# Start-up rescheduling: constants, first layer-norm tiles, weight folding and the first weight's maximum search

A Trainium2 kernel in raw Bass, reviewed for correctness before it was run.

## The reference

~~~python
import numpy as np
import jax
import jax.numpy as jnp
def _softmax(x, axis=-1):
    return jax.nn.softmax(x, axis=axis)
def _gelu(x):
    return jax.nn.gelu(x, approximate=True)
def _silu(x):
    return jax.nn.silu(x)
def _sigmoid(x):
    return jax.nn.sigmoid(x)
def _layernorm(x, axis=-1, eps=1e-05):
    m = jnp.mean(x, axis=axis, keepdims=True)
    v = jnp.var(x, axis=axis, keepdims=True)
    return (x - m) / jnp.sqrt(v + eps)
def _scatter_add(tgt, idx, src, axis=0):
    return tgt.at[idx].add(src)
def _segment_sum(src, seg, n):
    return jax.ops.segment_sum(src, seg, n)
kernel_name = 'mk_prb_d1_jaxref_r8_0d6f52'
def setup_inputs(seed: int=0):
    np.random.seed(seed)
    _w = jnp.asarray
    def _L0_attn_setup():
        import jax, jax.numpy as jnp
        import numpy as np
        DIM_IN, DIM_K, DIM_V, N_QUERY = (128, 128, 128, 8)
        def _kaiming_uniform(key, shape):
            fan_in = shape[-2] if len(shape) > 1 else shape[-1]
            gain = 1.0 / np.sqrt(3.0)
            bound = gain * np.sqrt(3.0 / fan_in)
            return jax.random.uniform(key, shape, jnp.float32, -bound, bound)
        key = jax.random.key(seed)
        kx, kq, kk, kv, ko = jax.random.split(key, 5)
        x = jax.random.normal(kx, (4, 256, DIM_IN), dtype=jnp.float32)
        proj_q = _kaiming_uniform(kq, (N_QUERY, DIM_IN, DIM_K))
        proj_k = _kaiming_uniform(kk, (DIM_IN, DIM_K))
        proj_v = _kaiming_uniform(kv, (DIM_IN, DIM_V))
        proj_o = _kaiming_uniform(ko, (N_QUERY, DIM_IN, DIM_V))
        return {'x': x, 'proj_q': proj_q, 'proj_k': proj_k, 'proj_v': proj_v, 'proj_o': proj_o}
    _L0_attn_in = _L0_attn_setup()
    def _L0_ffn_setup():
        import jax, jax.numpy as jnp
        import numpy as np
        A, M, H = (4, 128, 128)
        E, N = (8, 512)
        key = jax.random.key(seed)
        kx, k1, k2 = jax.random.split(key, 3)
        x = jax.random.normal(kx, (A, M, H), dtype=jnp.float32)
        w1 = jax.random.normal(k1, (E, H, N), dtype=jnp.float32) * 0.02
        w2 = jax.random.normal(k2, (E, N, H), dtype=jnp.float32) * 0.02
        return {'x': x, 'w1': w1, 'w2': w2}
    _L0_ffn_in = _L0_ffn_setup()
    _d = {'L0_attn_x': _L0_attn_in['x'], 'L0_attn_proj_q': _L0_attn_in['proj_q'], 'L0_attn_proj_k': _L0_attn_in['proj_k'], 'L0_attn_proj_v': _L0_attn_in['proj_v'], 'L0_attn_proj_o': _L0_attn_in['proj_o'], 'L0_ffn_w1': _L0_ffn_in['w1'], 'L0_ffn_w2': _L0_ffn_in['w2']}
    _x0 = _d['L0_attn_x']
    _d['L0_attn_x'] = jax.random.normal(jax.random.fold_in(jax.random.key(seed), 1), (8, 1024, 128), dtype=_x0.dtype)
    del _x0
    return _d
def reference(L0_attn_x, L0_attn_proj_q, L0_attn_proj_k, L0_attn_proj_v, L0_attn_proj_o, L0_ffn_w1, L0_ffn_w2):
    def _L0_attn_ref(x, proj_q, proj_k, proj_v, proj_o):
        import jax, jax.numpy as jnp
        import numpy as np
        DIM_IN, DIM_K, DIM_V, N_QUERY = (128, 128, 128, 8)
        def _kaiming_uniform(key, shape):
            fan_in = shape[-2] if len(shape) > 1 else shape[-1]
            gain = 1.0 / np.sqrt(3.0)
            bound = gain * np.sqrt(3.0 / fan_in)
            return jax.random.uniform(key, shape, jnp.float32, -bound, bound)
        Q = jnp.einsum('bnd,hdk->bhnk', x, proj_q)
        K = jnp.einsum('bmd,dk->bmk', x, proj_k)
        V = jnp.einsum('bmd,dv->bmv', x, proj_v)
        logits = jnp.einsum('bhnk,bmk->bhnm', Q, K)
        weights = jax.nn.softmax(logits, axis=-1)
        O = jnp.einsum('bhnm,bmv->bhnv', weights, V)
        Y = jnp.einsum('bhnv,hdv->bnd', O, proj_o)
        return Y
    def _L0_ffn_ref(x, w1, w2):
        import jax, jax.numpy as jnp
        import numpy as np
        A, M, H = (4, 128, 128)
        E, N = (8, 512)
        mid = jnp.einsum('amh,ehn->aemn', x, w1)
        out = jnp.einsum('aemn,enh->amh', mid, w2)
        return out
    x = L0_attn_x
    xn = _layernorm(x, axis=-1)
    x = x + _L0_attn_ref(xn, L0_attn_proj_q, L0_attn_proj_k, L0_attn_proj_v, L0_attn_proj_o) + _L0_ffn_ref(xn, L0_ffn_w1, L0_ffn_w2)
    return x
_drawn_inputs = setup_inputs
def setup_inputs(seed=0):
    import zlib
    import numpy as np
    out = dict(_drawn_inputs(seed))
    spreads = {}
    factors = {}
    for name, (base, spread) in spreads.items():
        noise = np.random.default_rng([zlib.crc32(name.encode()), seed]).standard_normal(out[name].shape)
        drawn = base * np.exp(spread * noise) if base else spread * noise
        out[name] = jnp.asarray(drawn.astype(out[name].dtype))
    for name, factor in factors.items():
        out[name] = (out[name] * factor).astype(out[name].dtype)
    return out
~~~

## The kernel before

This version passed the check below.

Parts that the change does not touch are left out, as marked.

~~~python
import math
import concourse.bass as bass
from concourse import mybir
from contextlib import ExitStack
F32, F16, U32 = mybir.dt.float32, mybir.dt.float16, mybir.dt.uint32
ALU = mybir.AluOpType
ACT = mybir.ActivationFunctionType
AX_X, AX_XY = mybir.AxisListType.X, mybir.AxisListType.XY
P = 128
EPS = 1e-5
TINY = 2.0 ** -100
EXPONENT = 0x7F800000
LOG_BOOST = math.log(16.0)
def attention_ffn(nc, x, wq, wk, wv, wo, w1, w2, out):
    B, N, D = x.shape
    H = wq.shape[0]
    E, _, M = w1.shape
    assert D == P and N == 1024 and H == 8 and M == 512
    NT = N // P
    HT = NT // 2
    TILES = B * NT
    PAIRS = B * H
    BLOCKS = 2 * PAIRS
    UNITS = 4 * BLOCKS
    PERIODS = UNITS + 9
    MC = M // P
    YW = P + 2
    BANK = 512
    SB = 6
    PR = 4
    RING = 12
    KEEP = 3 * NT
    AHEAD = NT + 2
    FIRST_TILES = ((0, HT), (HT, HT), (NT, AHEAD - NT))
# ... lines 35 to 37 left out
    with ctx:
        def sb(name, shape, dt):
            return ctx.enter_context(nc.sbuf_tensor(name, shape, dt))
        def pb(name, shape, dt=F32):
            return ctx.enter_context(nc.psum_tensor(name, shape, dt))
        def sem(name):
            return ctx.enter_context(nc.semaphore(name))
# ... lines 45 to 53 left out
        minus_half = sb("minus_half", [P, AHEAD], F32)
        a_hi = sb("a_hi", [P, H, P], F16)
        a_lo = sb("a_lo", [P, H, P], F16)
        c_hi = sb("c_hi", [P, H, YW], F16)
        c_lo = sb("c_lo", [P, H, YW], F16)
        c32 = sb("c32", [P, H * P], F32)
        f32w = sb("f32w", [P, D], F32)
        f_hi = sb("f_hi", [P, D], F16)
        f_lo = sb("f_lo", [P, D], F16)
        amax = sb("amax", [P, 3], F32)
        amax_one = sb("amax_one", [1, 3], F32)
        ones_row = sb("ones_row", [1, P], F32)
        amax_floor = sb("amax_floor", [P, 3], F32)
        scale = sb("scale", [P, 3], F32)
        inv_scale = sb("inv_scale", [P, 3], F32)
        ident = sb("ident", [P, P], F32)
        ident16 = sb("ident16", [P, P], F16)
        centre = sb("centre", [P, P], F32)
        g_hi = sb("g_hi", [P, 2, BANK], F16)
        g_lo = sb("g_lo", [P, 2, BANK], F16)
        key_max = sb("key_max", [P, 2, P], F16)
        minus_max = sb("minus_max", [P, 2, P], F16)
        pr32 = sb("pr32", [P, PR, N], F32)
        pr_hi = sb("pr_hi", [P, RING, N], F16)
        pr_lo = sb("pr_lo", [P, RING, N], F16)
        t_hi = sb("t_hi", [P, BANK], F16)
        t_lo = sb("t_lo", [P, BANK], F16)
        recip = sb("recip", [P, 2, 2], F32)
        y_tmp = sb("y_tmp", [P, 2, 2, D], F32)
# ... lines 83 to 86 left out
        wkv = sb("wkv", [P, 2, P], F32)
        wkvT = sb("wkvT", [P, 2 * P], F32)
        wq_first = sb("wq_first", [P, H], F32)
        boost = sb("boost", [P, 1], F32)
        wq_sb = pr32[:, 0, :].rearrange("p (h k) -> p h k", h=H)
        wo_sb = pr32[:, 1, :].rearrange("p (h k) -> p h k", h=H)
        wqT = pr32[:, 2, :].rearrange("p (h d) -> p h d", h=H)
        woT = pr32[:, 3, :]
        s_ps = pb("s_ps", [P, SB * BANK])
        t_ps = pb("t_ps", [P, 2 * BANK])
        q_in, o_in, kv_in = sem("q_in"), sem("o_in"), sem("kv_in")
        x_in = [sem("x_in%d" % n) for n in range(5)]
        w1_in, w2_in = sem("w1_in"), sem("w2_in")
        consts, slot_set = sem("consts"), sem("slot_set")
        transposed, evacuated, kv_ready, folded, c_copied = (
            sem(n) for n in ("transposed", "evacuated", "kv_ready", "folded", "c_copied"))
        wq_first_ready = sem("wq_first_ready")
        amax_ready, amax_rowed, amax_found, amax_spread, scales_a, scales, hi_ready, weights_ready = (
            sem(n) for n in ("amax_ready", "amax_rowed", "amax_found", "amax_spread", "scales_a", "scales", "hi_ready",
                             "weights_ready"))
        ln_stats, ln_mean, ln_var, ln_rstd, ln_xn32, ln_hi, xn_ready = (
            sem(n) for n in ("ln_stats", "ln_mean", "ln_var", "ln_rstd", "ln_xn32", "ln_hi", "xn_ready"))
        xT_ps, xT_ready = sem("xT_ps"), sem("xT_ready")
        g_ps, g_hi_ready, g_lo_ready = sem("g_ps"), sem("g_hi_ready"), sem("g_lo_ready")
        high_done, keys_max, turned, max_found, rowed, bias_ready = (
            sem(n) for n in ("high_done", "keys_max", "turned", "max_found", "rowed", "bias_ready"))
        scores_ready, exp_done, p_hi_ready, p_lo_ready = (
            sem(n) for n in ("scores_ready", "exp_done", "p_hi_ready", "p_lo_ready"))
        pv_done, t_hi_ready, t_lo_ready = sem("pv_done"), sem("t_hi_ready"), sem("t_lo_ready")
        y_ps, y_recip, y_scaled, y_added = sem("y_ps"), sem("y_recip"), sem("y_scaled"), sem("y_added")
        ffn_ps, ffn_scaled, ffn_added = sem("ffn_ps"), sem("ffn_scaled"), sem("ffn_added")
        w1_turned, w1_evacuated, f_ps, f_copied = (
            sem(n) for n in ("w1_turned", "w1_evacuated", "f_ps", "f_copied"))
        stored = sem("stored")
        block = ctx.enter_context(nc.Block())
        def x_hi(tile, count=1):
# ... lines 123 to 129 left out
        def head(k):
            return (k // 2) % H
        def bank(u, half):
            at = (2 * u + half) % SB
            return s_ps[:, at * BANK:(at + 1) * BANK]
# ... lines 135 to 137 left out
        a_ps = s_ps[:, 4 * BANK:6 * BANK]
        def c_ps(half):
            return s_ps[:, (2 + half) * BANK:(3 + half) * BANK]
        def first_turned(first):
# ... lines 142 to 144 left out
        def sum_bank(k):
            return t_ps[:, (k % 2) * BANK:(k % 2 + 1) * BANK]
        W1_BANK, FOLD_BANK = 0, 1
        FOLDS = {4: 0, 5: 1}
        def turn_bank(n):
            return sum_bank(FOLD_BANK) if n < 4 else sum_bank(summing(n) + 1)
        def maxima_turned(u):
            if u % 4 == 2:
                return bank(u + 1, 1)[:, 0:P // 2].bitcast(F16)
            return turn_bank(u)[:, 0:P // 2].bitcast(F16)
        def maxima_row(u):
            return turn_bank(u + 1)[:, 2 * P:3 * P]
        def ffn_tile(n):
            pair, at = divmod(n, 8)
            late = pair - (PAIRS - NT)
            if at == 4:
                tile = pair - 2 if late < 0 else PAIRS - NT - 1 + 2 * late
            elif at == 0 and late >= 0:
                tile = PAIRS - NT - 2 + 2 * late
            else:
                return None
            return tile if 0 <= tile < TILES else None
        def turn_tile(n):
            pair, at = divmod(n, 8)
            if n == 4:
                return NT
            return pair + NT if at == 0 and pair >= 1 and pair + NT < TILES else None
        def ln_slot(tile):
            return AHEAD + tile % 2
        def ln_tile(pair):
            return pair + AHEAD if 0 <= pair and pair + AHEAD < TILES else None
        def projected(k):
            return bank(4 * (k - 1) + 2, 1) if k >= 1 else sum_bank(0)
        def head_part(k, g):
            return bank(4 * k + 12 + g, 1)
        SPREAD = {5: 1, 9: 2}
        def amax_row(n):
            return bank(0, 0)[0:1, 0:P] if n is None else bank(n + 1, 0)[0:1, 0:P]
        def amax_spread_ps(n):
            return bank(0, 1)[:, 0:1] if n is None else bank(n + 2, 0)[:, 0:1]
        def ffn_part(n):
            return bank(n + 1, 0)[:, 0:D]
        F_CENTRED = 7
        def turned_part(n):
            return bank(n + 1, 0)[:, 0:P].bitcast(F16)
        @block.sync
        def _(sp):
            sp.dma_start(wkv[:, 0, :], wk).then_inc(kv_in, 16)
            sp.dma_start(wkv[:, 1, :], wv).then_inc(kv_in, 16)
            sp.dma_start(xacc[:, 0:HT, :], x_tiles[:, 0:HT, :]).then_inc(x_in[0], 16)
            sp.dma_start(xacc[:, HT:NT, :], x_tiles[:, HT:NT, :]).then_inc(x_in[1], 16)
            sp.dma_start(wo_sb, wo.rearrange("h d v -> d h v")).then_inc(o_in, 16)
            sp.dma_start(xacc[:, NT:AHEAD, :], x_tiles[:, NT:AHEAD, :]).then_inc(x_in[2], 16)
# ... lines 198 to 201 left out
            for b in range(B):
                for half in range(2):
                    k = 2 * (b * H + H - 1) + half
                    first = query_tile(k)
                    sp.wait_ge(ffn_added, first + HT)
                    sp.wait_ge(y_added, 2 * k + 2)
                    sp.dma_start(out_tiles[:, first:first + HT, :], xacc[:, first:first + HT, :]).then_inc(stored, 16)
            sp.wait_ge(stored, 16 * 2 * B)
        @block.gpsimd
        def _(pool):
            pool.memset(ident[:, :], 0.0).then_inc(consts, 1)
            pool.memset(minus_half[:, :], -0.5).then_inc(consts, 1)
            pool.wait_ge(consts, 1)
            pool.affine_select(out=ident[:, :], in_=ident[:, :], compare_op=ALU.not_equal, fill=1.0,
                               base=0, pattern=[[-1, P]], channel_multiplier=1).then_inc(consts, 1)
            pool.wait_ge(consts, 3)
            pool.tensor_copy(centre[:, :], ident[:, :]).then_inc(consts, 1)
            pool.wait_ge(consts, 5)
            pool.memset(centre[0:1, :], -1.0).then_inc(consts, 1)
            pool.wait_ge(consts, 6)
            pool.memset(centre[0:1, 0:1], 0.0).then_inc(consts, 1)
            def first_rstd(g):
                first, count = FIRST_TILES[g]
                pool.wait_ge(ln_var, g + 1)
                pool.tensor_tensor(rstd[:, first:first + count], var_eps[:, first:first + count],
                                   minus_half[:, 0:count], ALU.pow).then_inc(ln_rstd, count)
            def xn_low(tile, row, tiles):
                pool.wait_ge(ln_hi, tile + tiles)
                if tile:
                    pool.wait_ge(xn_ready, tile)
                at = tile % KEEP
                pool.tensor_tensor(xn_lo[:, at:at + tiles, 1:D], xn32[:, row:row + tiles, 1:D],
                                   xn_hi[:, at:at + tiles, 1:D], ALU.subtract).then_inc(xn_ready, tiles)
            first_rstd(0)
            first_rstd(1)
            xn_low(0, 0, HT)
            xn_low(HT, HT, HT)
            first_rstd(2)
            def normalise_next(tile):
                pool.wait_ge(ln_rstd, tile + 1)
                pool.wait_ge(ln_hi, tile)
                pool.wait_ge(xn_ready, tile)
                slot = ln_slot(tile)
                pool.tensor_scalar(xn32[:, 0, 1:D], xacc[:, tile, 1:D], mean_var[:, slot, 0:1],
                                   rstd[:, slot:slot + 1], ALU.subtract, ALU.mult).then_inc(ln_xn32, 1)
            def p_low(u):
                pool.wait_ge(p_hi_ready, u + 1)
# ... lines 249 to 258 left out
                pool.tensor_tensor(acc, acc, y_tmp[:, g, :, :], ALU.add).then_inc(y_added, 1)
            def add_ffn(tile, head_adds):
                acc = xacc[:, tile, :]
                pool.wait_ge(y_added, head_adds)
                pool.wait_ge(ffn_scaled, tile + 1)
                pool.tensor_tensor(acc, acc, ffn_tmp[:, :], ALU.add).then_inc(ffn_added, 1)
            head_adds = ffn_adds = 0
            for n in range(PERIODS + 1):
                k, at = divmod(n, 4)
                if n == 2:
                    xn_low(NT, NT, AHEAD - NT)
                if 1 <= n < UNITS:
                    p_low(n - 1)
                if at == 0 and 0 <= k - 3 < BLOCKS:
                    add_head(k - 3, 0, ffn_adds)
                    head_adds += 1
                if (tile := ffn_tile(n)) is not None:
                    add_ffn(tile, head_adds)
                    ffn_adds += 1
                if at == 1 and 0 <= k - 3 < BLOCKS - 1:
                    add_head(k - 3, 1, ffn_adds)
                    head_adds += 1
                if (tile := ln_tile(n // 8 - 1)) is not None:
                    if n % 8 == 0:
                        slot = ln_slot(tile)
                        pool.wait_ge(ln_var, tile - AHEAD + len(FIRST_TILES) + 1)
                        pool.tensor_tensor(rstd[:, slot:slot + 1], var_eps[:, slot:slot + 1], minus_half[:, 0:1], ALU.pow)\
                            .then_inc(ln_rstd, 1)
                    if n % 8 == 1:
                        normalise_next(tile)
                    if n % 8 == 4:
                        xn_low(tile, 0, 1)
        @block.scalar
        def _(act):
            act.dma_start(wq_sb, wq.rearrange("h d k -> d h k")).then_inc(q_in, 16)
            act.wait_ge(consts, 3)
            act.activation(ident16[:, :], ident[:, :], ACT.Copy).then_inc(consts, 1)
            def split_high(tile, row, tiles):
                act.wait_ge(ln_xn32, tile + tiles)
                if tile > NT:
                    act.wait_ge(ln_hi, tile)
                at = tile % KEEP
                act.activation(xn_hi[:, at:at + tiles, 1:D], xn32[:, row:row + tiles, 1:D], ACT.Copy)\
                   .then_inc(ln_hi, tiles)
            def empty_w1(e):
                act.wait_ge(w1_turned, e + 1)
                act.activation(w1T[:, e, :], sum_bank(W1_BANK), ACT.Copy).then_inc(w1_evacuated, 1)
            def high_of_a(first, count):
                heads = a_ps.rearrange("p (h k) -> p h k", h=H)[:, first:first + count, :]
                act.activation(a_hi[:, first:first + count, :], heads, ACT.Copy, scale=inv_scale[:, 0:1])\
                   .then_inc(hi_ready, 1)
            def empty_c(half):
                act.wait_ge(folded, half + 2)
                act.activation(c32[:, half * BANK:(half + 1) * BANK], c_ps(half), ACT.Copy).then_inc(c_copied, 1)
            split_high(0, 0, HT)
            split_high(HT, HT, HT)
            act.wait_ge(transposed, 3)
            act.activation(woT, s_ps[:, N:2 * N], ACT.Copy).then_inc(evacuated, 1)
            act.wait_ge(scales, 1)
            high_of_a(0, 1)
            def g_high(k):
                act.wait_ge(g_ps, k + 1)
                act.activation(g_hi[:, k % 2, :], projected(k), ACT.Copy).then_inc(g_hi_ready, 1)
            def exponentials(u):
                act.wait_ge(scores_ready, u + 1)
                if u >= PR:
                    act.wait_ge(p_lo_ready, u - PR + 1)
                act.activation(pr32[:, u % PR, :], both_banks(u), ACT.Exp, bias=boost[:, 0:1], scale=scale[:, 0:1])\
                   .then_inc(exp_done, 1)
            def p_high(u):
                act.wait_ge(exp_done, u + 1)
                if u >= RING:
                    act.wait_ge(pv_done, (u - RING) // 4 + 1)
                act.activation(pr_hi[:, u % RING, :], pr32[:, u % PR, :], ACT.Copy).then_inc(p_hi_ready, 1)
            def t_high(k):
                act.wait_ge(pv_done, k + 1)
                if k >= 1:
                    act.wait_ge(y_ps, 2 * k)
                act.activation(t_hi[:, :], sum_bank(k), ACT.Copy).then_inc(t_hi_ready, 1)
            g_high(0)
            empty_c(0)
            high_of_a(1, H - 1)
            empty_c(1)
            for n in range(PERIODS):
# ... lines 343 to 353 left out
                if at != 1 and 1 <= n <= UNITS:
                    p_high(n - 1)
                if n % 8 == 4 and (tile := ln_tile(n // 8 - 1)) is not None:
                    split_high(tile, 0, 1)
                if n == 7:
                    act.wait_ge(scales, 2)
                    act.activation(c_hi[:, :, 0:P], c32[:, :].rearrange("p (h k) -> p h k", h=H), ACT.Copy,
                                   scale=inv_scale[:, 1:2]).then_inc(hi_ready, 1)
        @block.tensor
        def _(pe):
            def three_pass(dst, lhs_hi, lhs_lo, rhs_hi, rhs_lo, start=True, stop=True):
                pe.matmul(dst, lhs_hi, rhs_hi, start=start, stop=False)
                pe.matmul(dst, lhs_hi, rhs_lo, start=False, stop=False)
                return pe.matmul(dst, lhs_lo, rhs_hi, start=False, stop=stop)
            def keep_going(count):
                for n in range(count):
                    pe.matmul(sum_bank(0).rearrange("p (n c) -> p n c", c=P), ident16[:, :],
                              ident16[:, :].unsqueeze(1).to_broadcast([P, 4, P]), start=True, stop=True)
            pe.wait_ge(consts, 7)
            keep_going(6)
            pe.wait_ge(kv_in, 32)
            for n in range(2):
                last = pe.matmul(t_ps[:, n * P:(n + 1) * P], wkv[:, n, :], centre[:, :], start=True, stop=True)
            last.then_inc(transposed, 1)
            pe.wait_ge(q_in, 16)
            for h in range(H):
                last = pe.transpose(s_ps[:, h * P:(h + 1) * P], wq_sb[:, h, :], ident[:, :])
            last.then_inc(transposed, 1)
            pe.wait_ge(kv_ready, 1)
            keep_going(5)
            pe.wait_ge(evacuated, 1)
            for h in range(H):
                last = pe.matmul(a_ps[:, h * P:(h + 1) * P], wqT[:, h, :], wkvT[:, 0:P], start=True, stop=True)
            last.then_inc(folded, 1)
            pe.wait_ge(o_in, 16)
            for h in range(H):
                last = pe.transpose(s_ps[:, N + h * P:N + (h + 1) * P], wo_sb[:, h, :], ident[:, :])
            last.then_inc(transposed, 1)
            def fold_c(half):
                pe.wait_ge(evacuated, 2)
                if half == 1:
                    pe.wait_ge(xT_ready, NT)
                pe.matmul(c_ps(half), wkvT[:, P:2 * P], woT[:, half * BANK:(half + 1) * BANK], start=True, stop=True)\
                  .then_inc(folded, 1)
            def turn_tiles(first):
                pe.wait_ge(xn_ready, first + HT)
                if first:
                    pe.wait_ge(evacuated, 2)
                for t in range(first, first + HT):
                    at = (t - first) * 2 * P
                    pe.transpose(first_turned(first)[:, at:at + P], xn_hi[:, t, :], ident16[:, :])
                    last = pe.transpose(first_turned(first)[:, at + P:at + 2 * P], xn_lo[:, t, :], ident16[:, :])
                last.then_inc(xT_ps, 1)
            def row_of_amax(weight, n):
                pe.wait_ge(amax_ready, weight + 1)
                pe.matmul(amax_row(n), amax[:, weight:weight + 1], ident[:, :], start=True, stop=True)\
                  .then_inc(amax_rowed, 1)
            def spread_amax(weight, n):
                pe.wait_ge(amax_found, weight + 1)
                pe.matmul(amax_spread_ps(n), ones_row[0:1, :], amax_one[0:1, weight:weight + 1], start=True, stop=True)\
                  .then_inc(amax_spread, 1)
            def turn_w1(e):
                if e == 0:
                    pe.wait_ge(w1_in, 16)
                    pe.wait_ge(g_lo_ready, 1)
                else:
                    pe.wait_ge(w1_evacuated, e)
                for c in range(MC):
                    last = pe.transpose(sum_bank(W1_BANK)[:, c * P:(c + 1) * P], w1_sb[:, e, c * P:(c + 1) * P], ident[:, :])
                last.then_inc(w1_turned, 1)
            def project(k):
                tile = query_tile(k)
                pe.wait_ge(xT_ready, tile + HT)
                three_pass(projected(k), a_hi[:, head(k), :], a_lo[:, head(k), :], x_hi(tile, HT), x_lo(tile, HT))\
                    .then_inc(g_ps, 1)
            def high_pass(u, half):
                k, j = divmod(u, 4)
                if half == 0:
                    if j == 0:
                        pe.wait_ge(g_hi_ready, k + 1)
# ... lines 434 to 464 left out
                if half == 1:
                    last.then_inc(high_done, 1)
            def low_passes(u):
                k, j = divmod(u, 4)
# ... lines 469 to 471 left out
                for t in range(NT):
# ... lines 473 to 475 left out
                    last = pe.matmul(dst, x_lo(batch_tile(k) + t), g_hi[:, k % 2, j * P:(j + 1) * P],
                                     start=False, stop=True, skip_group_check=True)
                last.then_inc(scores_ready, 1)
            def turn_keys_max(u):
                pe.wait_ge(keys_max, u + 1)
# ... lines 481 to 484 left out
                if u == 4:
                    pe.wait_ge(w1_evacuated, E)
                pe.transpose(maxima_turned(u), key_max[:, u % 2, :], ident16[:, :]).then_inc(turned, 1)
            def max_to_row(u):
                pe.wait_ge(max_found, u + 1)
# ... lines 490 to 514 left out
            def fold_ffn(e):
# ... lines 516 to 523 left out
                if e == E - 1:
                    last.then_inc(f_ps, 1)
            def chunk(n, place, first=True, rest=True):
                if n < 4 and rest:
                    turn_w1(2 * n + place)
# ... lines 529 to 536 left out
            def head_out(k, g):
                c_h, c_l = c_hi[:, head(k), :], c_lo[:, head(k), :]
                dst = head_part(k, g)
                for q in range(2):
                    cols = slice((2 * g + q) * P, (2 * g + q + 1) * P)
                    last = three_pass(dst[:, q * 256:q * 256 + YW], t_hi[:, cols], t_lo[:, cols], c_h, c_l)
                last.then_inc(y_ps, 1)
            def small_products(n):
                k, at = divmod(n, 4)
# ... lines 546 to 549 left out
                if n == F_CENTRED:
                    pe.wait_ge(f_copied, 1)
                    pe.matmul(ffn_part(n), centre[:, :], f32w[:, :], start=True, stop=True).then_inc(f_ps, 1)
                if n in SPREAD:
                    row_of_amax(SPREAD[n], n)
# ... lines 555 to 558 left out
                if at == 3 and 0 <= k - 2 < BLOCKS:
# ... lines 560 to 564 left out
                    head_out(k - 2, 0)
                if (tile := ffn_tile(n)) is not None:
                    pe.wait_ge(weights_ready, 4)
                    three_pass(ffn_part(n), x_hi(tile), x_lo(tile), f_hi[:, :], f_lo[:, :]).then_inc(ffn_ps, 1)
                if (tile := turn_tile(n)) is not None:
                    pe.wait_ge(xn_ready, tile + 1)
                    pe.transpose(turned_part(n)[:, 0:P], xn_hi[:, tile % KEEP, :], ident16[:, :])
                    pe.transpose(turned_part(n)[:, P:2 * P], xn_lo[:, tile % KEEP, :], ident16[:, :]).then_inc(xT_ps, 1)
                if at == 0 and 0 <= k - 3 < BLOCKS:
                    head_out(k - 3, 1)
            keep_going(8)
            row_of_amax(0, None)
            turn_tiles(0)
            spread_amax(0, None)
            keep_going(5)
            pe.wait_ge(weights_ready, 1)
            project(0)
            turn_tiles(HT)
            fold_c(0)
            for n in range(PERIODS):
                at = n % 4
                if n < UNITS:
                    high_pass(n, 0)
                if 1 <= n <= UNITS and at != 3:
                    max_to_row(n - 1)
                if n < UNITS:
                    high_pass(n, 1)
                if 1 <= n <= UNITS and at == 3:
                    max_to_row(n - 1)
                if n == 0:
                    fold_c(1)
                chunk(n, 0)
                small_products(n)
                if 1 <= n <= UNITS:
                    low_passes(n - 1)
                if at == 2:
                    chunk(n, 1, rest=False)
                if n < UNITS:
                    turn_keys_max(n)
                chunk(n, 1, first=at != 2)
        @block.vector
        def _(dve):
            dve.memset(xn_hi[:, :, 0:1], 1.0).then_inc(slot_set, 1)
            dve.memset(xn_lo[:, :, 0:1], 0.0).then_inc(slot_set, 1)
            dve.memset(boost[:, :], LOG_BOOST).then_inc(slot_set, 1)
            dve.memset(c_hi[:, :, P:YW], 0.0).then_inc(slot_set, 1)
            dve.memset(c_lo[:, :, P:YW], 0.0).then_inc(slot_set, 1)
            dve.memset(minus_max[:, :, :], 0.0).then_inc(slot_set, 1)
            dve.wait_ge(slot_set, 6)
            dve.memset(c_hi[0:1, :, P:P + 1], 1.0).then_inc(slot_set, 1)
            dve.memset(ones_row[:, :], 1.0).then_inc(slot_set, 1)
            dve.wait_ge(slot_set, 8)
            def tile_mean(slot):
                dve.bn_aggr(mean_var[:, slot, :], stats[:, slot, :]).then_inc(ln_mean, 1)
            def normalise(tile, slot, row):
                dve.tensor_scalar(xn32[:, row, 1:D], xacc[:, tile, 1:D], mean_var[:, slot, 0:1],
                                  rstd[:, slot:slot + 1], ALU.subtract, ALU.mult).then_inc(ln_xn32, 1)
            def split_high(tile, row, tiles):
                dve.wait_ge(ln_xn32, tile + tiles)
                dve.wait_ge(ln_hi, tile)
                at = tile % KEEP
                dve.tensor_copy(xn_hi[:, at:at + tiles, 1:D], xn32[:, row:row + tiles, 1:D]).then_inc(ln_hi, tiles)
            def find_amax(n, source):
                dve.tensor_reduce(amax[:, n:n + 1], source, AX_X, ALU.max, apply_absolute_value=True)\
                   .then_inc(amax_ready, 1)
            def reduce_amax(weight, n):
                dve.wait_ge(amax_rowed, weight + 1)
                dve.tensor_reduce(amax_one[0:1, weight:weight + 1], amax_row(n), AX_X, ALU.max).then_inc(amax_found, 1)
            def power_of_two(weight, n):
                dve.wait_ge(amax_spread, weight + 1)
                dve.tensor_scalar_max(amax_floor[:, weight:weight + 1], amax_spread_ps(n), TINY).then_inc(scales_a, 1)
                dve.wait_ge(scales_a, 2 * weight + 1)
                dve.tensor_scalar(scale[:, weight:weight + 1].bitcast(U32), amax_floor[:, weight:weight + 1].bitcast(U32),
                                  EXPONENT, None, ALU.bitwise_and).then_inc(scales_a, 1)
                dve.wait_ge(scales_a, 2 * weight + 2)
                dve.reciprocal(inv_scale[:, weight:weight + 1], scale[:, weight:weight + 1]).then_inc(scales, 1)
                dve.wait_ge(scales, weight + 1)
            def low_of_a(first, count):
                heads = a_ps.rearrange("p (h k) -> p h k", h=H)[:, first:first + count, :]
                dve.wait_ge(hi_ready, 1 if first == 0 else 2)
                dve.scalar_tensor_tensor(out=a_lo[:, first:first + count, :], in0=heads, scalar=inv_scale[:, 0:1],
                                         in1=a_hi[:, first:first + count, :], op0=ALU.mult, op1=ALU.subtract)\
                   .then_inc(weights_ready, 1)
            dve.wait_ge(transposed, 1)
            dve.tensor_copy(wkvT[:, :], t_ps[:, 0:2 * P]).then_inc(kv_ready, 1)
            def tile_stats(g):
                first, count = FIRST_TILES[g]
                dve.wait_ge(x_in[g], 16)
                for t in range(first, first + count):
                    dve.bn_stats(stats[:, t, :], xacc[:, t, :]).then_inc(ln_stats, 1)
            def tile_means(g):
                first, count = FIRST_TILES[g]
                for t in range(first, first + count):
                    dve.wait_ge(ln_stats, t + 1)
                    tile_mean(t)
                dve.wait_ge(ln_mean, first + count)
                dve.tensor_scalar_add(var_eps[:, first:first + count], mean_var[:, first:first + count, 1], EPS)\
                   .then_inc(ln_var, 1)
            def normalise_first(g, begin=0, end=HT):
                first, count = FIRST_TILES[g]
                dve.wait_ge(ln_rstd, first + count)
                for t in range(first + begin, first + min(end, count)):
                    normalise(t, t, t)
            def copy_first(first):
                dve.wait_ge(xT_ps, first // HT + 1)
                dve.tensor_copy(xT[:, :, first * P:(first + HT) * P].rearrange("p k (t c) -> p k t c", c=P),
                                first_turned(first).rearrange("p (t k c) -> p k t c", k=2, c=P)).then_inc(xT_ready, HT)
            tile_stats(0)
            wq_turned = s_ps[:, 0:N].rearrange("p (h d) -> p h d", h=H)
            dve.wait_ge(transposed, 2)
            dve.tensor_copy(wq_first[:, :], wq_turned[:, :, 0]).then_inc(wq_first_ready, 1)
            dve.wait_ge(wq_first_ready, 1)
            dve.tensor_tensor(wqT, wq_turned, wq_first[:, :].unsqueeze(2).to_broadcast([P, H, P]), ALU.subtract)\
               .then_inc(evacuated, 1)
            tile_means(0)
            tile_stats(1)
            tile_means(1)
            normalise_first(0)
            dve.wait_ge(folded, 1)
            find_amax(0, a_ps)
            normalise_first(1, 0, 2)
            reduce_amax(0, None)
            normalise_first(1, 2, 4)
            power_of_two(0, None)
            copy_first(0)
            low_of_a(0, 1)
            tile_stats(2)
            tile_means(2)
            copy_first(HT)
            def g_low(k):
                dve.wait_ge(g_hi_ready, k + 1)
                dve.tensor_tensor(g_lo[:, k % 2, :], projected(k), g_hi[:, k % 2, :], ALU.subtract).then_inc(g_lo_ready, 1)
            def max_of_keys(u):
                dve.wait_ge(high_done, u + 1)
                dve.tensor_reduce(key_max[:, u % 2, :], both_banks(u).rearrange("p (t q) -> p q t", q=P),
                                  AX_X, ALU.max).then_inc(keys_max, 1)
            def find_max(u):
                dve.wait_ge(turned, u + 1)
                dve.tensor_reduce(minus_max[:, u % 2, 0:1], maxima_turned(u), AX_X, ALU.max, negate=True)\
                   .then_inc(max_found, 1)
            def place_bias(u):
# ... lines 706 to 729 left out
            def scale_ffn(n, tile):
                dve.wait_ge(ffn_ps, tile + 1)
                if tile >= 1:
                    dve.wait_ge(ffn_added, tile)
                dve.tensor_scalar(ffn_tmp[:, :], ffn_part(n), scale[:, 2:3], None, ALU.mult).then_inc(ffn_scaled, 1)
            def copy_turned(n, tile):
                at = (tile % KEEP) * P
# ... lines 737 to 739 left out
            def between_maxima(n):
# ... lines 741 to 765 left out
                if n == 10:
                    dve.tensor_scalar(f_hi[:, :], f32w[:, :], inv_scale[:, 2:3], None, ALU.mult).then_inc(hi_ready, 1)
            def before_bias(n):
                pair, at = divmod(n, 8)
                if at == 0 and (tile := ln_tile(pair)) is not None:
                    if pair == 0:
                        dve.wait_ge(x_in[3], 16)
                    if tile == 2 * NT:
                        dve.wait_ge(x_in[4], 16)
                    dve.bn_stats(stats[:, ln_slot(tile), :], xacc[:, tile, :]).then_inc(ln_stats, 1)
                if at == 1 and (tile := ln_tile(pair)) is not None:
                    dve.wait_ge(ln_stats, tile + 1)
                    dve.wait_ge(ln_xn32, tile - 1)
                    tile_mean(ln_slot(tile))
                if at == 3 and (tile := ln_tile(pair)) is not None:
                    dve.wait_ge(ln_mean, tile + 1)
                    slot = ln_slot(tile)
                    dve.tensor_scalar_add(var_eps[:, slot:slot + 1], mean_var[:, slot, 1:2], EPS).then_inc(ln_var, 1)
                if n < 4:
                    dve.wait_ge(w1_turned, 2 * n + 2)
                    dve.tensor_copy(w1T[:, 2 * n + 1, :], sum_bank(W1_BANK)).then_inc(w1_evacuated, 1)
                if n == 0:
                    normalise_first(2)
                if n == 1:
                    split_high(NT, NT, AHEAD - NT)
                if n == 4:
                    dve.wait_ge(c_copied, 2)
                    find_amax(1, c32[:, :])
                if n == 8:
                    dve.wait_ge(f_copied, 2)
                    find_amax(2, f32w[:, :])
                if n == 8:
                    dve.wait_ge(hi_ready, 3)
# ... lines 799 to 823 left out
_INS = ['L0_attn_x', 'L0_attn_proj_q', 'L0_attn_proj_k', 'L0_attn_proj_v', 'L0_attn_proj_o', 'L0_ffn_w1', 'L0_ffn_w2']
def kernel(**inputs):
# ... lines 826 to 831 left out
    for name in _INS:
        a = _np.ascontiguousarray(inputs[name])
        arrays[f"in_{name}_dram"] = a
        args.append(nc.dram_tensor(f"in_{name}_dram", a.shape, _mybir.dt.from_np(a.dtype), kind="ExternalInput").ap())
    shape = inputs['L0_attn_x'].shape
    args.append(nc.dram_tensor("out_0_dram", shape, _mybir.dt.float32, kind="ExternalOutput").ap())
# ... lines 838 to 841 left out
~~~

## The change

The change shortens the path to the first attention scores. The tensor engine starts its warm-up matmuls as soon as `ident16` exists. The maximum over the folded query/key weight is taken in two halves, so the first half overlaps the second half's matmuls. Work not needed yet moves out of the prologue: `fold_c(0)` goes behind the first high pass. The statistics, rstd, normalisation and turning of tiles 8 and 9 are spread over the early periods.

~~~diff
--- before.py
+++ after.py
@@ -59,9 +59,9 @@
         c32 = sb("c32", [P, H * P], F32)
         f32w = sb("f32w", [P, D], F32)
         f_hi = sb("f_hi", [P, D], F16)
         f_lo = sb("f_lo", [P, D], F16)
-        amax = sb("amax", [P, 3], F32)
+        amax = sb("amax", [P, 4], F32)
         amax_one = sb("amax_one", [1, 3], F32)
         ones_row = sb("ones_row", [1, P], F32)
         amax_floor = sb("amax_floor", [P, 3], F32)
         scale = sb("scale", [P, 3], F32)
@@ -96,9 +96,9 @@
         t_ps = pb("t_ps", [P, 2 * BANK])
         q_in, o_in, kv_in = sem("q_in"), sem("o_in"), sem("kv_in")
         x_in = [sem("x_in%d" % n) for n in range(5)]
         w1_in, w2_in = sem("w1_in"), sem("w2_in")
-        consts, slot_set = sem("consts"), sem("slot_set")
+        consts, rounded, slot_set = sem("consts"), sem("rounded"), sem("slot_set")
         transposed, evacuated, kv_ready, folded, c_copied = (
             sem(n) for n in ("transposed", "evacuated", "kv_ready", "folded", "c_copied"))
         wq_first_ready = sem("wq_first_ready")
         amax_ready, amax_rowed, amax_found, amax_spread, scales_a, scales, hi_ready, weights_ready = (
@@ -165,9 +165,9 @@
                 return None
             return tile if 0 <= tile < TILES else None
         def turn_tile(n):
             pair, at = divmod(n, 8)
-            if n == 4:
+            if n == 12:
                 return NT
             return pair + NT if at == 0 and pair >= 1 and pair + NT < TILES else None
         def ln_slot(tile):
             return AHEAD + tile % 2
@@ -178,9 +178,9 @@
         def head_part(k, g):
             return bank(4 * k + 12 + g, 1)
         SPREAD = {5: 1, 9: 2}
         def amax_row(n):
-            return bank(0, 0)[0:1, 0:P] if n is None else bank(n + 1, 0)[0:1, 0:P]
+            return bank(0, 0)[0:1, 0:2 * P] if n is None else bank(n + 1, 0)[0:1, 0:P]
         def amax_spread_ps(n):
             return bank(0, 1)[:, 0:1] if n is None else bank(n + 2, 0)[:, 0:1]
         def ffn_part(n):
             return bank(n + 1, 0)[:, 0:D]
@@ -215,11 +215,11 @@
             pool.affine_select(out=ident[:, :], in_=ident[:, :], compare_op=ALU.not_equal, fill=1.0,
                                base=0, pattern=[[-1, P]], channel_multiplier=1).then_inc(consts, 1)
             pool.wait_ge(consts, 3)
             pool.tensor_copy(centre[:, :], ident[:, :]).then_inc(consts, 1)
+            pool.wait_ge(consts, 4)
+            pool.memset(centre[0:1, :], -1.0).then_inc(consts, 1)
             pool.wait_ge(consts, 5)
-            pool.memset(centre[0:1, :], -1.0).then_inc(consts, 1)
-            pool.wait_ge(consts, 6)
             pool.memset(centre[0:1, 0:1], 0.0).then_inc(consts, 1)
             def first_rstd(g):
                 first, count = FIRST_TILES[g]
                 pool.wait_ge(ln_var, g + 1)
@@ -235,9 +235,8 @@
             first_rstd(0)
             first_rstd(1)
             xn_low(0, 0, HT)
             xn_low(HT, HT, HT)
-            first_rstd(2)
             def normalise_next(tile):
                 pool.wait_ge(ln_rstd, tile + 1)
                 pool.wait_ge(ln_hi, tile)
                 pool.wait_ge(xn_ready, tile)
@@ -264,9 +263,11 @@
                 pool.tensor_tensor(acc, acc, ffn_tmp[:, :], ALU.add).then_inc(ffn_added, 1)
             head_adds = ffn_adds = 0
             for n in range(PERIODS + 1):
                 k, at = divmod(n, 4)
-                if n == 2:
+                if n == 4:
+                    first_rstd(2)
+                if n == 7:
                     xn_low(NT, NT, AHEAD - NT)
                 if 1 <= n < UNITS:
                     p_low(n - 1)
                 if at == 0 and 0 <= k - 3 < BLOCKS:
@@ -291,9 +292,9 @@
         @block.scalar
         def _(act):
             act.dma_start(wq_sb, wq.rearrange("h d k -> d h k")).then_inc(q_in, 16)
             act.wait_ge(consts, 3)
-            act.activation(ident16[:, :], ident[:, :], ACT.Copy).then_inc(consts, 1)
+            act.activation(ident16[:, :], ident[:, :], ACT.Copy).then_inc(rounded, 1)
             def split_high(tile, row, tiles):
                 act.wait_ge(ln_xn32, tile + tiles)
                 if tile > NT:
                     act.wait_ge(ln_hi, tile)
@@ -307,14 +308,14 @@
                 heads = a_ps.rearrange("p (h k) -> p h k", h=H)[:, first:first + count, :]
                 act.activation(a_hi[:, first:first + count, :], heads, ACT.Copy, scale=inv_scale[:, 0:1])\
                    .then_inc(hi_ready, 1)
             def empty_c(half):
-                act.wait_ge(folded, half + 2)
+                act.wait_ge(folded, half + 3)
                 act.activation(c32[:, half * BANK:(half + 1) * BANK], c_ps(half), ACT.Copy).then_inc(c_copied, 1)
             split_high(0, 0, HT)
-            split_high(HT, HT, HT)
             act.wait_ge(transposed, 3)
             act.activation(woT, s_ps[:, N:2 * N], ACT.Copy).then_inc(evacuated, 1)
+            split_high(HT, HT, HT)
             act.wait_ge(scales, 1)
             high_of_a(0, 1)
             def g_high(k):
                 act.wait_ge(g_ps, k + 1)
@@ -368,10 +369,11 @@
             def keep_going(count):
                 for n in range(count):
                     pe.matmul(sum_bank(0).rearrange("p (n c) -> p n c", c=P), ident16[:, :],
                               ident16[:, :].unsqueeze(1).to_broadcast([P, 4, P]), start=True, stop=True)
-            pe.wait_ge(consts, 7)
-            keep_going(6)
+            pe.wait_ge(rounded, 1)
+            keep_going(5)
+            pe.wait_ge(consts, 6)
             pe.wait_ge(kv_in, 32)
             for n in range(2):
                 last = pe.matmul(t_ps[:, n * P:(n + 1) * P], wkv[:, n, :], centre[:, :], start=True, stop=True)
             last.then_inc(transposed, 1)
@@ -383,9 +385,10 @@
             keep_going(5)
             pe.wait_ge(evacuated, 1)
             for h in range(H):
                 last = pe.matmul(a_ps[:, h * P:(h + 1) * P], wqT[:, h, :], wkvT[:, 0:P], start=True, stop=True)
-            last.then_inc(folded, 1)
+                if h % HT == HT - 1:
+                    last.then_inc(folded, 1)
             pe.wait_ge(o_in, 16)
             for h in range(H):
                 last = pe.transpose(s_ps[:, N + h * P:N + (h + 1) * P], wo_sb[:, h, :], ident[:, :])
             last.then_inc(transposed, 1)
@@ -404,10 +407,12 @@
                     pe.transpose(first_turned(first)[:, at:at + P], xn_hi[:, t, :], ident16[:, :])
                     last = pe.transpose(first_turned(first)[:, at + P:at + 2 * P], xn_lo[:, t, :], ident16[:, :])
                 last.then_inc(xT_ps, 1)
             def row_of_amax(weight, n):
-                pe.wait_ge(amax_ready, weight + 1)
-                pe.matmul(amax_row(n), amax[:, weight:weight + 1], ident[:, :], start=True, stop=True)\
+                pe.wait_ge(amax_ready, weight + 2)
+                if weight == 0:
+                    pe.matmul(amax_row(n)[:, P:2 * P], amax[:, 3:4], ident[:, :], start=True, stop=True)
+                pe.matmul(amax_row(n)[:, 0:P], amax[:, weight:weight + 1], ident[:, :], start=True, stop=True)\
                   .then_inc(amax_rowed, 1)
             def spread_amax(weight, n):
                 pe.wait_ge(amax_found, weight + 1)
                 pe.matmul(amax_spread_ps(n), ones_row[0:1, :], amax_one[0:1, weight:weight + 1], start=True, stop=True)\
@@ -571,17 +576,16 @@
                     pe.transpose(turned_part(n)[:, 0:P], xn_hi[:, tile % KEEP, :], ident16[:, :])
                     pe.transpose(turned_part(n)[:, P:2 * P], xn_lo[:, tile % KEEP, :], ident16[:, :]).then_inc(xT_ps, 1)
                 if at == 0 and 0 <= k - 3 < BLOCKS:
                     head_out(k - 3, 1)
-            keep_going(8)
+            keep_going(2)
             row_of_amax(0, None)
             turn_tiles(0)
             spread_amax(0, None)
-            keep_going(5)
+            keep_going(6)
             pe.wait_ge(weights_ready, 1)
             project(0)
             turn_tiles(HT)
-            fold_c(0)
             for n in range(PERIODS):
                 at = n % 4
                 if n < UNITS:
                     high_pass(n, 0)
@@ -591,8 +595,9 @@
                     high_pass(n, 1)
                 if 1 <= n <= UNITS and at == 3:
                     max_to_row(n - 1)
                 if n == 0:
+                    fold_c(0)
                     fold_c(1)
                 chunk(n, 0)
                 small_products(n)
                 if 1 <= n <= UNITS:
@@ -644,10 +649,8 @@
                 dve.wait_ge(hi_ready, 1 if first == 0 else 2)
                 dve.scalar_tensor_tensor(out=a_lo[:, first:first + count, :], in0=heads, scalar=inv_scale[:, 0:1],
                                          in1=a_hi[:, first:first + count, :], op0=ALU.mult, op1=ALU.subtract)\
                    .then_inc(weights_ready, 1)
-            dve.wait_ge(transposed, 1)
-            dve.tensor_copy(wkvT[:, :], t_ps[:, 0:2 * P]).then_inc(kv_ready, 1)
             def tile_stats(g):
                 first, count = FIRST_TILES[g]
                 dve.wait_ge(x_in[g], 16)
                 for t in range(first, first + count):
@@ -669,28 +672,30 @@
                 dve.wait_ge(xT_ps, first // HT + 1)
                 dve.tensor_copy(xT[:, :, first * P:(first + HT) * P].rearrange("p k (t c) -> p k t c", c=P),
                                 first_turned(first).rearrange("p (t k c) -> p k t c", k=2, c=P)).then_inc(xT_ready, HT)
             tile_stats(0)
+            dve.wait_ge(transposed, 1)
+            dve.tensor_copy(wkvT[:, :], t_ps[:, 0:2 * P]).then_inc(kv_ready, 1)
+            tile_means(0)
+            tile_stats(1)
             wq_turned = s_ps[:, 0:N].rearrange("p (h d) -> p h d", h=H)
             dve.wait_ge(transposed, 2)
             dve.tensor_copy(wq_first[:, :], wq_turned[:, :, 0]).then_inc(wq_first_ready, 1)
             dve.wait_ge(wq_first_ready, 1)
             dve.tensor_tensor(wqT, wq_turned, wq_first[:, :].unsqueeze(2).to_broadcast([P, H, P]), ALU.subtract)\
                .then_inc(evacuated, 1)
-            tile_means(0)
-            tile_stats(1)
             tile_means(1)
             normalise_first(0)
             dve.wait_ge(folded, 1)
-            find_amax(0, a_ps)
+            find_amax(3, a_ps[:, 0:BANK])
+            dve.wait_ge(folded, 2)
+            find_amax(0, a_ps[:, BANK:2 * BANK])
             normalise_first(1, 0, 2)
             reduce_amax(0, None)
             normalise_first(1, 2, 4)
             power_of_two(0, None)
             copy_first(0)
             low_of_a(0, 1)
-            tile_stats(2)
-            tile_means(2)
             copy_first(HT)
             def g_low(k):
                 dve.wait_ge(g_hi_ready, k + 1)
                 dve.tensor_tensor(g_lo[:, k % 2, :], projected(k), g_hi[:, k % 2, :], ALU.subtract).then_inc(g_lo_ready, 1)
@@ -783,11 +788,15 @@
                     dve.tensor_scalar_add(var_eps[:, slot:slot + 1], mean_var[:, slot, 1:2], EPS).then_inc(ln_var, 1)
                 if n < 4:
                     dve.wait_ge(w1_turned, 2 * n + 2)
                     dve.tensor_copy(w1T[:, 2 * n + 1, :], sum_bank(W1_BANK)).then_inc(w1_evacuated, 1)
-                if n == 0:
+                if n == 2:
+                    tile_stats(2)
+                if n == 3:
+                    tile_means(2)
+                if n == 5:
                     normalise_first(2)
-                if n == 1:
+                if n == 6:
                     split_high(NT, NT, AHEAD - NT)
                 if n == 4:
                     dve.wait_ge(c_copied, 2)
                     find_amax(1, c32[:, :])
~~~

## The check

The check is the build for the chip, then a run in the instruction-level simulator with its race detector on. The run must end, and the outputs must be finite and agree with the reference within bounds. The ways it can end:

A. it passes
B. a data race: two accesses to the same memory (SBUF, PSUM or DRAM) that nothing orders, a PSUM bank conflict among them
C. a semaphore race: a wait that different increments can meet, or an increment or clear that is not ordered with a wait and can change what the wait sees
D. deadlock or hang: instructions wait on each other for ever, whether the build finds the cycle, the simulator stops, or the run times out
E. NaN or inf turns up in an output or on the way
F. wrong values: finite, but they differ from the reference by more than the check allows
G. a read of memory that was never written or still holds another tile's data, or an access out of bounds
H. the build refuses the kernel: no space, an operand or instruction that the hardware rules do not allow, or a check of the builder such as low-precision accumulation
I. the chip stops the program with an error

## The review, before the run

**Constants.** `ident16` now signals `rounded`, so all six `consts` increments come from the pool. They are two memsets, `affine_select`, the copy and two row memsets. The waits at 1, 3, 4, 5 and 6 match that sequence. PE reads `ident16` after `rounded` 1, and `ident` and `centre` after `consts` 6. Safe.

**Split maximum.** `amax_ready` goes 1 (column 3), 2 (column 0), 3 and 4. `row_of_amax` waits `weight + 2`, that is 2, 3 and 4. `amax` has four columns. `amax_row(None)` is 256 wide, and both halves are written before `amax_rowed`. The second `start=True` in that bank clears written-bits, not data, and each matmul is a complete group. DVE reads bank 4 while PE writes bank 5, so there is no bank collision.

**`folded`.** It counts 1 and 2 for the halves of A, then 3 and 4 for `fold_c`. DVE waits 1 and 2, and `empty_c` waits `half + 3`. Correct.

**`fold_c(0)` moved.** It writes bank 2 after `evacuated` 2. The period-0 high pass uses banks 0 and 1, and bank 2 is next needed by period 1. `g_high(0)` precedes `empty_c(0)` on the scalar engine, so no cycle forms.

**DVE prologue order.** `wkvT` is copied before `kv_ready`, which still guards `keep_going(5)` on `sum_bank(0)`. `tile_stats(0)` before `transposed` 1 depends only on a DMA. Moving `split_high(HT, HT, HT)` behind the `woT` copy is harmless, because `transposed` 3 does not need it.

**Deferred tiles 8 and 9.** This is the place that deserves the least trust. `ln_stats`, `ln_mean`, `ln_var` and `ln_xn32` are counters that assume tile order. With `AHEAD = NT + 2 = 10`, `ln_tile(0)` is 10, so `before_bias` already handles tile 10 in periods 0, 1 and 3.

- Before the loop, `tile_stats(0)` and `tile_stats(1)` leave `ln_stats` at 8. `tile_stats(2)` used to raise it to 10 there.
- At n=0 the branch `if at == 0 and (tile := ln_tile(pair)) is not None` runs `bn_stats` for tile 10. `ln_stats` becomes 9, where it used to become 11.
- At n=1 the branch for `at == 1` executes `dve.wait_ge(ln_stats, tile + 1)`, which needs 11. The missing two increments come from `if n == 2: tile_stats(2)`, later in the same DVE stream. Only DVE's `bn_stats` calls increment this semaphore, so the wait can never be met.
- The next line, `dve.wait_ge(ln_xn32, tile - 1)`, needs 9. `ln_xn32` is 8, because `normalise_first(2)` moved from n=0 to n=5. The pool's first `normalise_next` comes at n=9, so no other engine supplies it.

DVE therefore stops in period 1. The `w1T` copy for e=3 follows that wait in `before_bias(1)`, so `w1_evacuated` never reaches 4. PE blocks in `turn_w1(4)` at the latest. Then the pool's `first_rstd(2)` waits for `ln_var` 3 for ever. The final `stored` wait is never satisfied.

Even past that point the order is doubtful. At n=3 tile 10's `ln_var` increment precedes that of `tile_means(2)`, so `first_rstd(2)`'s count would no longer identify its group. `turn_tile` gives tile 9 at n=8 but tile 8 only at n=12, which reverses the order `xT_ps` and `xT_ready` count in.

**Earlier failure of another kind.** None found. The PSUM reuse up to period 1 is ordered by `evacuated`, `kv_ready`, `amax_found`, `weights_ready` and `xT_ready`, among others. Dtypes and shapes are legal. No unwritten operand is read before the stall. Some bodies are left out, but they are unchanged, and the old prologue met the `ln_stats` wait exactly at 11.

A 2%, B 2%, C 2%, D 91%, E 0.5%, F 1%, G 1%, H 0.3%, I 0.2%

Forecast: D.

## The result

The version deadlocked.

~~~text
DeadlockException: Deadlock detected!
simulate(): machine quiescent with 26 timeline(s) still parked — deadlock:
  core 0 I-135: parked on SemWait { wait: SyncWait { sync_type: semaphore, id: 147, ant_name: Some("p_hi_ready"), wait_mode: sem_ge_imm, wait_value: Some(1), wait_reg: None }, receive_overhead_ns: 35 }
  core 0 I-137: parked on DeviceAcquire { device: Engine { engine: Pool, component: WAIT_STAGE }, role: OTHER, parts: DeviceParts { mask: 65535, mode: 0 } }
  core 0 I-139: parked on DeviceAcquire { device: Engine { engine: Pool, component: WAIT_STAGE }, role: OTHER, parts: DeviceParts { mask: 65535, mode: 0 } }
  core 0 I-140: parked on DeviceAcquire { device: Engine { engine: Pool, component: WAIT_STAGE }, role: OTHER, parts: DeviceParts { mask: 65535, mode: 0 } }
  core 0 I-2882: parked on SemWait { wait: SyncWait { sync_type: semaphore, id: 159, ant_name: Some("w1_turned"), wait_mode: sem_ge_imm, wait_value: Some(5), wait_reg: None }, receive_overhead_ns: 8 }
  core 0 I-2884: parked on DeviceAcquire { device: Engine { engine: Activation, component: WAIT_STAGE }, role: OTHER, parts: DeviceParts { mask: 65535, mode: 0 } }
  core 0 I-2886: parked on DeviceAcquire { device: Engine { engine: Activation, component: WAIT_STAGE }, role: OTHER, parts: DeviceParts { mask: 65535, mode: 0 } }
  core 0 I-2888: parked on DeviceAcquire { device: Engine { engine: Activation, component: WAIT_STAGE }, role: OTHER, parts: DeviceParts { mask: 65535, mode: 0 } }
  core 0 I-2890: parked on DeviceAcquire { device: Engine { engine: Activation, component: WAIT_STAGE }, role: OTHER, parts: DeviceParts { mask: 65535, mode: 0 } }
  core 0 I-2892: parked on DeviceAcquire { device: Engine { engine: Activation, component: WAIT_STAGE }, role: OTHER, parts: DeviceParts { mask: 65535, mode: 0 } }
  core 0 I-2894: parked on DeviceAcquire { device: Engine { engine: Activation, component: WAIT_STAGE }, role: OTHER, parts: DeviceParts { mask: 65535, mode: 0 } }
  core 0 I-2896: parked on DeviceAcquire { device: Engine { engine: Activation, component: WAIT_STAGE }, role: OTHER, parts: DeviceParts { mask: 65535, mode: 0 } }
  core 0 I-2898: parked on DeviceAcquire { device: Engine { engine: Activation, component: WAIT_STAGE }, role: OTHER, parts: DeviceParts { mask: 65535, mode: 0 } }
  core 0 I-30717: parked on SemWait { wait: SyncWait { sync_type: semaphore, id: 127, ant_name: Some("ln_stats"), wait_mode: sem_ge_imm, wait_value: Some(11), wait_reg: None }, receive_overhead_ns: 11 }
[cut]
~~~

## The repair

A later version passed the same check. Against the failing version:

~~~diff
--- before.py
+++ after.py
@@ -160,21 +160,23 @@
             if at == 4:
                 tile = pair - 2 if late < 0 else PAIRS - NT - 1 + 2 * late
             elif at == 0 and late >= 0:
                 tile = PAIRS - NT - 2 + 2 * late
             else:
                 return None
             return tile if 0 <= tile < TILES else None
         def turn_tile(n):
             pair, at = divmod(n, 8)
+            if n == 8:
+                return NT
             if n == 12:
-                return NT
-            return pair + NT if at == 0 and pair >= 1 and pair + NT < TILES else None
+                return NT + 1
+            return pair + NT if at == 0 and pair >= 2 and pair + NT < TILES else None
         def ln_slot(tile):
             return AHEAD + tile % 2
         def ln_tile(pair):
             return pair + AHEAD if 0 <= pair and pair + AHEAD < TILES else None
         def projected(k):
             return bank(4 * (k - 1) + 2, 1) if k >= 1 else sum_bank(0)
         def head_part(k, g):
             return bank(4 * k + 12 + g, 1)
         SPREAD = {5: 1, 9: 2}
@@ -258,21 +260,21 @@
                 pool.tensor_tensor(acc, acc, y_tmp[:, g, :, :], ALU.add).then_inc(y_added, 1)
             def add_ffn(tile, head_adds):
                 acc = xacc[:, tile, :]
                 pool.wait_ge(y_added, head_adds)
                 pool.wait_ge(ffn_scaled, tile + 1)
                 pool.tensor_tensor(acc, acc, ffn_tmp[:, :], ALU.add).then_inc(ffn_added, 1)
             head_adds = ffn_adds = 0
             for n in range(PERIODS + 1):
                 k, at = divmod(n, 4)
+                if n == 0:
+                    first_rstd(2)
                 if n == 4:
-                    first_rstd(2)
-                if n == 7:
                     xn_low(NT, NT, AHEAD - NT)
                 if 1 <= n < UNITS:
                     p_low(n - 1)
                 if at == 0 and 0 <= k - 3 < BLOCKS:
                     add_head(k - 3, 0, ffn_adds)
                     head_adds += 1
                 if (tile := ffn_tile(n)) is not None:
                     add_ffn(tile, head_adds)
                     ffn_adds += 1
@@ -766,42 +768,42 @@
                     dve.wait_ge(f_ps, 1)
                     dve.tensor_copy(f32w[:, :], sum_bank(FOLD_BANK)[:, 0:D]).then_inc(f_copied, 1)
                 if n == F_CENTRED:
                     dve.wait_ge(f_ps, 2)
                     dve.tensor_copy(f32w[:, :], ffn_part(n)).then_inc(f_copied, 1)
                 if n == 10:
                     dve.tensor_scalar(f_hi[:, :], f32w[:, :], inv_scale[:, 2:3], None, ALU.mult).then_inc(hi_ready, 1)
             def before_bias(n):
                 pair, at = divmod(n, 8)
+                if n == 0:
+                    tile_stats(2)
+                    tile_means(2)
                 if at == 0 and (tile := ln_tile(pair)) is not None:
                     if pair == 0:
                         dve.wait_ge(x_in[3], 16)
                     if tile == 2 * NT:
                         dve.wait_ge(x_in[4], 16)
                     dve.bn_stats(stats[:, ln_slot(tile), :], xacc[:, tile, :]).then_inc(ln_stats, 1)
                 if at == 1 and (tile := ln_tile(pair)) is not None:
                     dve.wait_ge(ln_stats, tile + 1)
-                    dve.wait_ge(ln_xn32, tile - 1)
+                    if tile >= AHEAD + 2:
+                        dve.wait_ge(ln_xn32, tile - 1)
                     tile_mean(ln_slot(tile))
                 if at == 3 and (tile := ln_tile(pair)) is not None:
                     dve.wait_ge(ln_mean, tile + 1)
                     slot = ln_slot(tile)
                     dve.tensor_scalar_add(var_eps[:, slot:slot + 1], mean_var[:, slot, 1:2], EPS).then_inc(ln_var, 1)
                 if n < 4:
                     dve.wait_ge(w1_turned, 2 * n + 2)
                     dve.tensor_copy(w1T[:, 2 * n + 1, :], sum_bank(W1_BANK)).then_inc(w1_evacuated, 1)
+                if n == 1:
+                    normalise_first(2)
                 if n == 2:
-                    tile_stats(2)
-                if n == 3:
-                    tile_means(2)
-                if n == 5:
-                    normalise_first(2)
-                if n == 6:
                     split_high(NT, NT, AHEAD - NT)
                 if n == 4:
                     dve.wait_ge(c_copied, 2)
                     find_amax(1, c32[:, :])
                 if n == 8:
                     dve.wait_ge(f_copied, 2)
                     find_amax(2, f32w[:, :])
                 if n == 8:
                     dve.wait_ge(hi_ready, 3)
~~~

## Which parts matter

Each of these was run through the same check:

- the repair without its part at lines 792 to 798 (from `if n == 2:`) of the failing version: failed with a data race ("RaceCondition: Single-core race (core 0) / READ(mean_var) without proper synchronization with prior op WRITE(mean_var) which is DVE instruction #75, but this READ is only synchronized with DVE instructions through #71. / Prior Instruction I-30751 : DVE BNStatsAggregate wait:S[ln_stats]>=9 out=[dt.float32@mean_var_set+16:[[24, 128], [1, 2]]] in=[dt.float32@stats_set+48:[[72, 128], [1, 6]]]  update:S[ln_mean]++1")
- only the part of the repair at lines 169 to 171 (from `if n == 12:`) of the failing version: deadlocked, as before
- only the part of the repair at lines 267 to 269 (from `if n == 4:`) of the failing version: deadlocked, as before
- only the part of the repair at lines 775 to 775 (from `if at == 0 and (tile := ln_tile(pair)) is not None:`) of the failing version: deadlocked, as before
- only the part of the repair at lines 783 to 783 (from `dve.wait_ge(ln_xn32, tile - 1)`) of the failing version: deadlocked, as before
- only the part of the repair at lines 792 to 798 (from `if n == 2:`) of the failing version: deadlocked, as before

## Why

**The fault.** The change moves the statistics and normalisation of tiles 8 and 9 (`FIRST_TILES[2]`) past the first steps of tile 10 in `before_bias`, which it leaves in place. `ln_stats` and `ln_xn32` are counted as if tiles came in ascending order.

`tile_stats(0)` and `tile_stats(1)` raise `ln_stats` to 8. In DVE code order the next steps are:

1. `before_bias(0)`: `ln_tile(0)` is 10, so `bn_stats` runs for tile 10 and `ln_stats` becomes 9.
2. `before_bias(1)`: `dve.wait_ge(ln_stats, tile + 1)` asks for 11.
3. `before_bias(2)`: `if n == 2: tile_stats(2)` holds the two missing increments.

The holder (step 3) stands after the waiter (step 2) in one in-order stream, and only DVE increments `ln_stats`. The wait can never be met. The message shows it: I-30717 is parked on `ln_stats` with value 11. Only tile 10's wait has that value, because `tile_means` asks for at most 10.

**The other engines.** DVE's copy for `w1` slice 3 stands later in `before_bias(1)`, so `w1_evacuated` cannot reach 4 and PE's `turn_w1(4)` cannot run. The scalar engine is parked on `w1_turned` 5, which is `empty_w1(4)`. The pool is parked on `p_hi_ready` 1, which is `p_low(0)` at n=1. PE's own entry is not in the printed part of the message.

**A second wait behind the first.** `dve.wait_ge(ln_xn32, tile - 1)` asks for 9. The prologue leaves 8, `normalise_first(2)` now stands at n=5, and the pool's first `normalise_next` comes at n=9.

**The repair.** Three DVE parts work together.

- The part at 775 puts `tile_stats(2)` and `tile_means(2)` first in `before_bias(0)`. `ln_stats` is then 11 before the wait. Alone it still deadlocked; the `ln_xn32` wait accounts for that, though that run's parked wait is not printed.
- The part at 783 skips the `ln_xn32` wait for tiles 10 and 11. This is a cure. The wait keeps tile t from overwriting the `mean_var` slot of tile t-2 before it is read, and slots 10 and 11 are first used by tiles 10 and 11. Alone it deadlocked, since the `ln_stats` wait comes earlier.
- The part at 792 to 798 removes the late copies and moves `normalise_first(2)` to n=1 and `split_high` to n=2. Alone it deadlocked, as then nothing computes these statistics. The repair without it raced on `mean_var`. In that mixture the statistics run twice, and at the second `tile_means(2)` the wait for `ln_mean` 10 is already met, so it orders nothing. That reader is inferred; the message does not name it.

The part at 267 moves `first_rstd(2)` to n=0 on the pool. DVE now needs `ln_rstd` 10 at n=1. With `first_rstd(2)` left at n=4, behind `p_low(0)` to `p_low(2)`, the two engines would probably wait for each other (not run). The part at 775, by running `tile_means(2)` at n=0, puts `ln_var` 3 back with its own group.

The part at 169 to 171 restores tile 8 before tile 9 in `turn_tile`. It concerns n=8 and later, which the failing run did not reach. Whether the reversed order would fail by itself is not settled, as the waits in `copy_turned` are left out.

The `rounded` semaphore, the split maximum, the `folded` counts and the moved `fold_c(0)` have nothing to do with it: the passing version keeps them unchanged.

## On a chip

Yes, the kernel would hang on a chip: the wait for `ln_stats` 11 stands before all of its remaining increments in the same in-order Vector queue. This rests on the code and on the Trainium skill's page "Debugging Trainium Hangs", which lists unsatisfiable semaphore waits as a cause of kernel hangs; it was not run on a chip.

## The review in hindsight

The review named the letter and the cause. The step that decided it was writing down the value of `ln_stats` at each trip: 8 before the loop, 9 after `before_bias(0)`, then a wait for 11 at n=1 with the missing increments at n=2 of the same stream. The tool reported that wait and that value.

It also read one line further, to `ln_xn32` needing 9 with 8 available. The repair's part at 783 and the deadlock that remained with the part at 775 alone agree with that.

A detail was wrong. It said "the pool's `first_rstd(2)` waits for `ln_var` 3 for ever". The pool is parked on `p_hi_ready` 1, so it never gets there: `first_rstd(2)` stands at n=4, and `p_low(0)` at n=1 comes first in the pool's loop. That order in the pool's loop was in the code shown.

The remarks on `ln_var` order and on `turn_tile` match lines the repair changed, but no run shows either failing by itself.

## What to carry to other kernels

When work on some tiles is moved later, list every semaphore those tiles increment and recompute its value at each wait of the tiles that now run first. A wait written as `tile + 1` assumes that all lower tiles have already counted, and on an in-order engine it hangs if those counts come later in the same stream and nothing else raises the semaphore. After the first unmet wait, check the next one too: here no single part of the repair was enough, and leaving the old late copies beside the new early ones gave a race, most likely because the counter had already passed the awaited value.
